# A change to a kernel

A Trainium2 kernel in raw Bass. Each change is traced through the code before it is run; then its result is given, and at the end why.

## The inputs

From the reference program:

~~~python
kernel_name = 'mk_flamingo_gated_d4_seqx_r8_242e2e'
~~~

The reference program's inputs, by name, type and shape:

~~~text
x: float32 [16, 64, 128]
ctx_1024: float32 [16, 64, 128]
fside_Bx16_0: float32 [16, 16]
mask_Bx1xSxS2_ff0: float32 [16, 1, 64, 64]
g_xattn: float32 [4]
g_ffn: float32 [4]
L0_xattn_Wq: float32 [128, 128]
L0_xattn_bq: float32 [128]
L0_xattn_Wk: float32 [128, 128]
L0_xattn_bk: float32 [128]
L0_xattn_Wv: float32 [128, 128]
L0_xattn_bv: float32 [128]
L0_ffn_W1: float32 [512, 128]
L0_ffn_b1: float32 [512]
L0_ffn_W2: float32 [128, 512]
L0_ffn_b2: float32 [128]
L0_ffn_scale: float32 []
L1_xattn_ln1_w: float32 [128]
L1_xattn_ln1_b: float32 [128]
L1_xattn_ln2_w: float32 [128]
L1_xattn_ln2_b: float32 [128]
L1_xattn_Wq: float32 [128, 1024]
L1_xattn_Wkv: float32 [128, 2048]
L1_xattn_Wout: float32 [1024, 128]
L1_ffn_clip_x: float32 [1]
L1_ffn_clip_down: float32 [1]
L1_ffn_w_gate: float32 [352, 128]
L1_ffn_w_up: float32 [352, 128]
L1_ffn_w_down: float32 [128, 352]
L2_xattn_wo_w: float32 [128, 128]
L2_xattn_wo_b: float32 [128]
L2_ffn_router_w: float32 [8, 128]
L2_ffn_gate_w: float32 [8, 352, 128]
L2_ffn_up_w: float32 [8, 352, 128]
L2_ffn_down_w: float32 [8, 128, 352]
L3_xattn_W_Q: float32 [128, 128]
L3_xattn_b_Q: float32 [128]
L3_xattn_W_K: float32 [128, 128]
L3_xattn_b_K: float32 [128]
L3_xattn_W_V: float32 [128, 128]
L3_xattn_b_V: float32 [128]
L3_xattn_W_O: float32 [128, 128]
L3_xattn_b_O: float32 [128]
L3_ffn_w1: float32 [8, 128, 512]
L3_ffn_b1: float32 [8, 512]
L3_ffn_w2: float32 [8, 512, 128]
L3_ffn_b2: float32 [8, 128]
L3_ffn_wr: float32 [128, 8]
L3_ffn_br: float32 [8]
~~~

## The kernel

This version passes the check below. Parts that the changes do not touch are left out, as marked.

~~~python
from contextlib import ExitStack
import concourse.bass as bass
from concourse import mybir
F32 = mybir.dt.float32
BF16 = mybir.dt.bfloat16
U32 = mybir.dt.uint32
I32 = mybir.dt.int32
ALU = mybir.AluOpType
ACT = mybir.ActivationFunctionType
AXX = mybir.AxisListType.X
RMAX = bass.bass_isa.ReduceOp.max
P = 128
B, S = 16, 64
NT = B * S // P
NTOK = B * S
NG, GT = 2, 512
TPG = GT // P
# ... lines 18 to 21 left out
EPS = 1e-5
# ... lines 23 to 41 left out
class Chain:
    def __init__(self, eng, sem, base=0):
        self.eng, self.sem, self.n, self.base = eng, sem, 0, base
    def __call__(self, ins):
        self.n += 1
        ins.then_inc(self.sem, 1)
        self.eng.wait_ge(self.sem, self.n + self.base)
PACK = [("ident", P), ("bdiag", P), ("hmask", NH), ("par", 2), ("erank", NE), ("gates", 8), ("lnw", 4), ("bq0", 1),
        ("bqk3", 2), ("clips", 2), ("lscale", 1), ("kmask", 4), ("qmask", 4), ("before", P), ("tileno", NSLOT)]
LNS = ["l0x", "ctx", "l0f", "l1a", "l1b", "l1f", "l2x", "l2f", "l3x", "l3f"]
TURNED = [n for n in LNS if n not in ("l1a", "l1f")]
def flamingo(nc, A, out):
    with ExitStack() as ctx:
        def sb(name, shape, dt=F32):
            return ctx.enter_context(nc.sbuf_tensor(name, shape, dt))
        def ps(name, shape, dt=F32):
            return ctx.enter_context(nc.psum_tensor(name, shape, dt))
        def sem(name):
            return ctx.enter_context(nc.semaphore(name))
        X = sb("X", [P, NT, P])
        C = sb("C", [P, NT, P])
        ctxT = sb("ctxT", [P, NTOK])
        packed = sb("packed", [P, sum(n for _, n in PACK)])
# ... lines 65 to 68 left out
        ident, bdiag, hmask, par, erank, gates, lnw, bq0, bqk3, clips, lscale, kmask, qmask, before, tileno = [place[n] for n, _ in PACK]
# ... lines 70 to 73 left out
        stats = sb("stats", [P, NT, 6])
        mean2 = sb("mean2", [P, NT])
        mean = sb("mean", [P, NT])
        diff = sb("diff", [P, NT])
        m2 = sb("m2", [P, NT])
        dd = sb("dd", [P, NT])
        var = sb("var", [P, NT])
        mhalf = sb("mhalf", [P, NT])
        rstd = sb("rstd", [P, NT])
        XN = sb("XN", [P, NT, P])
        XNT = sb("XNT", [P, NTOK])
        CT = sb("CT", [P, NTOK])
# ... lines 86 to 90 left out
        WALL = sb("WALL", [P, NE * sum(EXP2)])
# ... lines 92 to 157 left out
        SIL = sb("SIL", [P, 2, GT])
        TMP = sb("TMP", [P, NTOK])
# ... lines 160 to 165 left out
        mgT = CT[0:NE, :]
# ... lines 167 to 176 left out
        HB = flat[:, 2 * P:2 * P + 2 * GT].rearrange("p (r n) -> p r n", r=2)
        XST = sb("XST", [P, 2, P])
        YS = sb("YS", [P, 2, P])
        WST = sb("WST", [P, 2, sum(EXP2)])
# ... lines 181 to 183 left out
        pAB = ps("pAB", [P, 4, GT])
        pA, pB = pAB[:, 0:2, :], pAB[:, 2:4, :]
        pC = ps("pC", [P, 2, GT])
        pD = ps("pD", [P, GT])
        pE = ps("pE", [P, GT])
        pT = pE[:].bitcast(BF16)
        v_banks = [[pD[:], pC[:, 0, :], pC[:, 1, :], pA[:, 0, :]], [pD[:], pE[:], pA[:, 0, :], pA[:, 1, :]]]
        kv_banks = [pA[:, 0, :], pA[:, 1, :], pC[:, 0, :], pC[:, 1, :], pD, pE, pB[:, 0, :], pB[:, 1, :]]
        ld_x, ld_c, ld_c0, ld_ctx, ld_l0, ld_l0f, ld_l1, ld_l1f, ld_l2, ld_l3 = [
            sem("ld_" + n) for n in ("x", "context", "consts", "ctx", "l0", "l0f", "l1", "l1f", "l2", "l3")]
        cst = sem("cst")
        zeroed = sem("zeroed")
        tg_ready = sem("tg_ready")
        ln_bn, ln_ch, ln_var, ln_rstd, ln_xn, ln_tr, ln_T = [
            sem("ln_" + n) for n in ("bn", "ch", "var", "rstd", "xn", "tr", "T")]
# ... lines 199 to 202 left out
        a1 = {n: sem("a1_" + n) for n in ("q", "qmul", "qadd", "k", "kc", "v", "vc", "ct", "s", "sub", "exp", "ch",
                                          "norm", "tr", "et", "av", "ot", "o", "x")}
        f1 = {n: sem("f1_" + n) for n in ("wb", "wt", "wtc", "sd", "sb", "so", "amax", "all", "ex", "xq", "xt", "xtc",
                                          "gu", "silu", "h", "hamax", "hall", "hq", "o", "x")}
        names = ["v", "vc", "qk", "vs", "s", "sub", "exp", "ch", "rc", "tr", "et", "av", "on", "otr", "ot", "o", "x"]
# ... lines 208 to 217 left out
        def turn_of(k):
            return TURNED.index(LNS[k])
        ATT = [dict(s=ax[0], qall=XNT, kall=ctxT, wo=wo2, bo=bo2, scale=1.0, masked=True, free="read"),
               dict(s=ax[1], qall=QT, kall=KALL, wo=wo3, bo=bo3, scale=float(DK) ** -0.5, masked=False, free="sub")]
        MOE = [dict(cols=EXP2, nch=3), dict(cols=EXP3, nch=4)]
        @block.sync
        def _(sp):
            def load(dst, name, s):
                sp.dma_start(dst, A[name]).then_inc(s, 16)
            load(X[:], "x", ld_x)
# ... lines 228 to 232 left out
            load(C[:], "ctx", ld_c)
# ... lines 234 to 238 left out
            for dst, name in ((wq1, "wq1"), (wk1, "wk1"), (wv1, "wv1"), (wo1, "wo1"), (SH, "side")):
                load(dst[:], name, ld_l1)
# ... lines 241 to 246 left out
            for dst, name in ((wo2, "wo2"), (bo2, "bo2"), (amask, "amask"), (rt2, "rt2")):
                load(dst[:], name, ld_l2)
            for dst, name in ((wqk3, "wqk3"), (wv3, "wv3"), (bv3, "bv3"), (wo3, "wo3"), (bo3, "bo3"),
                              (rt3, "rt3"), (br3, "br3"), (b2_3, "b2_3")):
                load(dst[:], name, ld_l3)
# ... lines 252 to 255 left out
            for n, name in enumerate(("w2all", "w3all")):
# ... lines 257 to 261 left out
                width = NE * sum(MOE[n]["cols"])
# ... lines 263 to 284 left out
                send(NSLOT - 1, (NSLOT - 1) % 2)
            out_v = out.rearrange("b s d -> (b s) d").rearrange("(t p) d -> p t d", p=P)
            for g in range(NG):
                sp.wait_ge(fx["acc"], NG + g + 1)
                sp.dma_start(out_v[:, TPG * g:TPG * g + TPG, :], X[:, TPG * g:TPG * g + TPG, :]).then_inc(stored, 16)
            sp.wait_ge(stored, NG * 16)
        @block.gpsimd
        def _(pool):
            pool.memset(ones[:], 1.0).then_inc(cst, 1)
            pool.memset(mhalf[:], -0.5).then_inc(cst, 1)
            pool.memset(WR[:], 0.0).then_inc(zeroed, 1)
# ... lines 296 to 305 stand in the diff
            pool.memset(KM[:, 0, :], 0.0).then_inc(zeroed, 1)
            ln(3)
            ln(4)
            def shift(i):
                for h in range(2):
                    pool.wait_ge(a1["qmul"], i * 2 + h + 1)
                    if h == 0:
                        wait_past(pool, a1["s"], i)
                    qt = QT[:, h * 512:h * 512 + 512].rearrange("p (n q) -> p n q", q=S)
                    km = KALL[:, h * 512:h * 512 + 512].rearrange("p (n q) -> p n q", q=S)
                    for hp in range(4):
# ... lines 317 to 320 left out
            def context(i):
                wait_past(pool, a1["v"], i * 2)
                pool.tensor_copy(QS[:, 0, :], CT[:, bass.ds(i * P, P)]).then_inc(a1["ct"], 1)
            pool.wait_ge(ln_T, 2 * (turn_of(4) + 1))
# ... lines 325 to 330 left out
            ln(5)
# ... lines 332 to 337 left out
                wait_past(pool, s["s"], i - 1)
                pool.tensor_copy(QS[:, k, :], a["qall"][:, bass.ds(i * P, P)])
                pool.tensor_tensor(KM[:, k, 0:512].rearrange("p (b r s) -> p b r s", b=2, r=4),
                                   bc(a["kall"][:, bass.ds(i * P, P)].rearrange("p (b s) -> p b s", b=2), 2, 4),
                                   bc(bc(qmask, 2, S), 1, 2), ALU.mult).then_inc(s["qk"], 1)
                wait_past(pool, s["av"], i - 1)
                pool.tensor_copy(VS[:, k, :, :, :].rearrange("p b h n -> p (b h n)"),
                                 VALL[:].rearrange("p b h n -> p (b h n)")[:, bass.ds(i * 288, 288)]
                                 ).then_inc(s["vs"], 1)
            for n, a in enumerate(ATT):
                ln(6 + 2 * n)
# ... lines 349 to 358 stand in the diff
                ln(7 + 2 * n)
                if n == 0:
                    pool.wait_ge(fx["blank"], 32)
                pool.wait_ge(ln_xn, NT * (8 + 2 * n))
                pool.wait_ge(fx["slot"], n + 1)
                for t in range(NT):
                    pool.indirect_dma_start(xslots, bass.IndirectOffsetOnAxis(slot[:, t:t + 1], 0), XN[:, t, :], None
                                            ).then_inc(fx["sent"], 16)
                pool.wait_ge(fx["te"], n + 1)
                pool.wait_ge(fx["all"], 16 * (n + 1))
                first, second = MOE[n]["cols"]
# ... lines 370 to 377 left out
                with pool.Fori(0, (NSLOT - FIRST) // 2) as j:
                    for i in range(2):
                        weights(j * 2 + (FIRST + i), (FIRST + i) % 2)
                pool.wait_ge(fx["y0"], (n + 1) * 16 * ((NSLOT + 1) // 2))
                pool.wait_ge(fx["y1"], (n + 1) * 16 * (NSLOT // 2))
                for t in range(NT):
                    pool.indirect_dma_start(XN[:, t, :], None, yslots, bass.IndirectOffsetOnAxis(slot[:, t:t + 1], 0)
                                            ).then_inc(fx[f"g{t // TPG}"], 16)
        @block.scalar
        def _(act):
            act.preload_act_table(ACT.Exp)
# ... lines 389 to 400 stand in the diff
            act.preload_act_table(ACT.Sqrt)
            turned(0, XNT)
            act.wait_ge(a0["ss"], 1)
            act.activation(rn[:], ss[:], ACT.Sqrt).then_inc(a0["rn"], 1)
            act.preload_act_table(ACT.Gelu)
            act.wait_ge(ld_c0, 16)
            for g in range(NG):
                act.wait_ge(a0["q"], g + 1)
                act.activation(QT[:, g * GT:g * GT + GT], pB[:, g, :], ACT.Identity, bias=bq0).then_inc(a0["qc"], 1)
            turned(1, CT, lnw[:, 0:1], lnw[:, 1:2])
            turned(2, XNT)
            for n in range(NG * FF):
                g, c = n // FF, n % FF
                act.wait_ge(f0["h"], n + 1)
                act.activation(HT[:, c, g * GT:g * GT + GT], pA[:, n % 2, :], ACT.Gelu).then_inc(f0["gelu"], 1)
            act.preload_act_table(ACT.Exp)
            act.wait_ge(f1["wt"], 1)
            act.copy(WBT[:, 0:6, :].rearrange("p c n -> p (c n)"), pT[:, 0:768]).then_inc(f1["wtc"], 1)
            act.wait_ge(f1["wt"], 2)
            act.copy(WBT[:, 6:9, :].rearrange("p c n -> p (c n)"), pT[:, 0:384]).then_inc(f1["wtc"], 1)
            act.wait_ge(f1["sb"], 1)
            act.copy(sobc[:], pD[:, 0:P]).then_inc(f1["so"], 1)
            turned(4, XNT, lnw[:, 2:3], lnw[:, 3:4])
            km1 = KM[:].rearrange("p a n -> p (a n)")[:, 0:2048].rearrange("p (h b x s) -> p h b x s", h=HP, b=2, x=2)
            vm1 = VM[:].rearrange("p (b h n) -> p b h n", b=2, h=HP)
            def keys(i):
                for h in range(2):
                    act.wait_ge(a1["k"], i * 2 + h + 1)
                    for x in range(2):
                        r = slice(64 * x, 64 * x + 64)
                        last = act.copy(km1[r, 4 * h:4 * h + 4, :, x, :],
                                        pB[r, h, :].rearrange("p (h b s) -> p h b s", h=4, b=2))
                    last.then_inc(a1["kc"], 1)
            def values(i):
                for b in range(2):
                    act.wait_ge(a1["v"], i * 2 + b + 1)
                    for x in range(2):
                        r = slice(64 * x, 64 * x + 64)
                        last = act.copy(vm1[r, b, :, 64 * x:64 * x + 64],
                                        pB[r, b, :].rearrange("p (h d) -> p h d", h=HP))
                    last.then_inc(a1["vc"], 1)
            def exps(i):
                act.wait_ge(a1["sub"], i + 1)
                act.activation(E[:], E[:], ACT.Exp, scale=float(D1) ** -0.5).then_inc(a1["exp"], 1)
            def weights(i):
                for h in range(2):
                    act.wait_ge(a1["tr"], i * 2 + h + 1)
                    act.copy(ET[:, 4 * h:4 * h + 4, :].rearrange("p h q -> p (h q)"), pC[:, h, :]).then_inc(a1["et"], 1)
# ... lines 449 to 463 left out
            def values_of(n):
                s = ATT[n]["s"]
                for q in range(4):
                    act.wait_ge(s["v"], q + 1)
                    for w in range(2):
                        last = act.activation(
                            VALL[:, 4 * q:4 * q + 4, :, 8 * w:8 * w + 8].rearrange("p b h n -> p (b h) n"),
                            v_banks[n][q].rearrange("p (n w d) -> p n w d", w=2, d=DK)[:, :, w, :], ACT.Identity,
                            scale=par[:, w:w + 1])
# ... lines 473 to 475 left out
            act.activation(qs[:, 4:6], clips, ACT.Exp, scale=-1.0).then_inc(f1["ex"], 1)
            act.wait_ge(f1["xt"], 1)
            act.copy(XQT[:], pT).then_inc(f1["xtc"], 1)
            act.preload_act_table(ACT.Silu)
            for n in range(NG * 3):
# ... lines 481 to 484 left out
                act.activation(SIL[:, n % 2, :], pA[:, n % 2, :], ACT.Silu, scale=gsc[:, n % 3:n % 3 + 1]
                               ).then_inc(f1["silu"], 1)
            for n, a in enumerate(ATT):
                s = a["s"]
                turned(6 + 2 * n, XNT)
                act.preload_act_table(ACT.Exp)
                if n == 1:
                    act.wait_ge(ld_l3, 128)
                    for g in range(NG):
                        act.wait_ge(s["qk3"], 2 + g)
                        act.activation(QT[:, g * GT:g * GT + GT], pA[:, g, :], ACT.Identity, bias=bqk3[:, 0:1]
                                       ).then_inc(s["qk3c"], 1)
                def expx(i):
                    act.wait_ge(s["sub"], i + 1)
                    act.activation(E[:], E[:], ACT.Exp, scale=a["scale"]).then_inc(s["exp"], 1)
                def etx(i):
                    for h in range(2):
                        act.wait_ge(s["tr"], i * 2 + h + 1)
                        act.copy(ET[:, 4 * h:4 * h + 4, :].rearrange("p h q -> p (h q)"), pC[:, h, :]).then_inc(s["et"], 1)
                def otx(i):
                    act.wait_ge(s["otr"], i + 1)
                    act.copy(OT[:, 0, :], pE[:, 0:P]).then_inc(s["ot"], 1)
# ... lines 507 to 520 left out
                turned(7 + 2 * n, XNT)
                if n == 0:
# ... lines 523 to 525 left out
                    act.activation(KALL[:].rearrange("p (g n) -> p g n", g=NG), pB, ACT.Identity, bias=bqk3[:, 1:2]
                                   ).then_inc(ax[1]["qk3c"], 1)
                else:
# ... lines 529 to 531 left out
                    act.copy(mgT[:, 0:GT], pC[0:NE, 0, :]).then_inc(fx["mtc"], 1)
                    act.copy(mgT[:, GT:], pC[0:NE, 1, :]).then_inc(fx["mtc"], 1)
# ... lines 534 to 536 left out
                def weights(k, r):
                    e = act.value_load(te[0:1, bass.ds(k, 1)], min_val=0, max_val=NE - 1)
                    act.copy(WST[:, r, 0:first], WALL[:, bass.ds(e * wide, first)]).then_inc(fx["wa"], 1)
                def hidden(k, r):
# ... lines 541 to 544 left out
                    else:
                        act.wait_ge(fx["wd"], k + (NSLOT + 1))
                        wait_past(act, fx["dn"], k + (NSLOT - 1))
                        for c in range(4):
                            last = act.activation(HB[:, r, c * P:c * P + P], pA[:, r, c * P:c * P + P], ACT.Gelu,
                                                  bias=WST[:, r, wide - 4 + c:wide - 3 + c])
# ... lines 551 to 554 left out
                act.wait_ge(fx["all"], 16 * (n + 1))
                weights(0, 0)
                weights(1, 1)
                for k in range(FIRST):
                    hidden(k, k % 2)
                with act.Fori(0, (NSLOT - FIRST) // 2 - 1) as j:
                    for i in range(2):
                        hidden(j * 2 + (FIRST + i), (FIRST + i) % 2)
                for k in range(NSLOT - 2, NSLOT):
                    hidden(k, k % 2)
        @block.vector
        def _(dve):
# ... lines 567 to 607 stand in the diff
                dve.tensor_tensor(KV[:, t, :], kv_banks[t][:, 0:2 * P], bkv0[:], ALU.add).then_inc(a0["kvc"], 1)
            dve.wait_ge(ld_c0, 16)
            dve.tensor_copy(identb[:], ident)
            dve.wait_ge(tg_ready, 1)
            for x in range(2):
                half = slice(64 * x, 64 * x + 64)
                link(dve.tensor_scalar(gdiag[half], bdiag[half, half], TG[half, 0:1], None, ALU.mult))
            dve.wait_ge(a0["sq"], NT)
# ... lines 616 to 622 stand in the diff
            dve.tensor_tensor(na[:], ss[:, :, 0, :], nn[:], ALU.mult)
            link(dve.tensor_tensor(nb[:], ss[:, :, 1, :], nn[:], ALU.mult))
            link(dve.tensor_tensor(na[:], na[:], nb[:], ALU.mult))
            link(dve.tensor_scalar(na[:], na[:], -0.5, 1.5, ALU.mult, ALU.add))
            link(dve.tensor_tensor(nn[:], nn[:], na[:], ALU.mult))
            for q in range(2):
                kh = KV[:, 4 * q:4 * q + 4, 0:P].rearrange("p t (h d) -> p t h d", d=DK)
                dve.tensor_tensor(kh, kh, bc(nn[:, 4 * q:4 * q + 4, :], 3, DK), ALU.mult).then_inc(a0["kvn"], 1)
            dve.wait_ge(ld_c, 16)
            for t in range(NT):
                stat(t, C)
            for q in range(2):
                dve.wait_ge(a0["outer"], q + 1)
                pair = pA if q == 0 else pC[:]
# ... lines 637 to 658 stand in the diff
            for j, first in enumerate((1, 2, 9, 10)):
                last = dve.tensor_copy(FAC[:, j, :].rearrange("p (k b) -> p k b", k=4),
                                       byb[:, :, first:first + 7:2].rearrange("p b k -> p k b"))
            last.then_inc(f0["fac"], 1)
            dve.wait_ge(ld_l0f, 80)
            for g in range(NG):
                dve.wait_ge(f0["p"], g + 1)
                dve.scalar_tensor_tensor(PM[0:64, g * GT:g * GT + GT], pC[0:64, g, :], lscale[0:64],
                                         tokmask[0:64, g * GT:g * GT + GT], ALU.mult, ALU.mult).then_inc(f0["pm"], 1)
            dve.wait_ge(f0["e"], 1)
            dve.tensor_tensor(EM[0:64, :, :], bc(pD[0:64, 0:P], 1, 4), bc(kmask[0:64], 2, P), ALU.mult).then_inc(f0["em"], 1)
            for c in range(FF):
                half = slice(64 * (c % 2), 64 * (c % 2) + 64)
                even = pD[half, P:2 * P].rearrange("p (t c) -> p c t", c=4)
                last = dve.tensor_tensor(FM[half, c // 2, :].rearrange("p (k t) -> p k t", k=4),
                                         bc(even[:, c, :], 1, 4), bc(kmask[half], 2, 32), ALU.mult)
            last.then_inc(f0["em"], 1)
            link(dve.tensor_scalar(b2g[:], b2r[:], TG[:, 1:2], None, ALU.mult))
            dve.tensor_tensor(X[:], X[:], bc(b2g[:], 1, NT), ALU.add).then_inc(f0["b2"], 1)
            def masked(p):
                g, q = p // 2, p % 2
                dve.wait_ge(f0["g"], p + 1)
                dve.scalar_tensor_tensor(GM[:, q, g * GT:g * GT + GT], pB[:, p % 2, :], lscale,
                                         tokmask[:, g * GT:g * GT + GT], ALU.mult, ALU.mult).then_inc(f0["gm"], 1)
# ... lines 683 to 686 left out
            link(dve.tensor_copy(wam[:, 6:9], qs[:, 10:11].to_broadcast([P, 3])))
            link(dve.tensor_scalar(wsc[:], wam[:], 1e-30, 1.0 / QMAX, ALU.max, ALU.mult))
            link(dve.reciprocal(wrc[:], wsc[:]))
            masked(1)
            link(dve.tensor_tensor(WI, WR[:], bc(wrc[:], 2, P), ALU.mult))
            link(dve.tensor_scalar(WI, WI, QMAX, -QMAX - 1.0, ALU.min, ALU.max))
            masked(2)
            dve.tensor_scalar(WB[:], WI, ROUND, -ROUND, ALU.add, ALU.add).then_inc(f1["wb"], 1)
            dve.tensor_scalar(sdiag[:], ident, wsc[:, 6:7], None, ALU.mult).then_inc(f1["sd"], 1)
            masked(3)
            dve.wait_ge(f0["b2"], 1)
# ... lines 698 to 710 stand in the diff
                    if h == 0:
                        wait_past(dve, a1["qadd"], i * 2)
                    for hp in range(4):
                        sl = slice(2 * hp, 2 * hp + 2)
                        last = dve.tensor_tensor(
                            KALL[:, h * 512:h * 512 + 512].rearrange("p (n q) -> p n q", q=S)[:, sl, :],
                            pB[:, h, :].rearrange("p (n q) -> p n q", q=S)[:, sl, :],
                            bc(SC[:, 4 * h + hp, bass.ds(i * 2, 2)], 2, S), ALU.mult)
                    last.then_inc(a1["qmul"], 1)
            def largest(i):
                dve.wait_ge(a1["s"], i + 1)
                dve.tensor_reduce(mx[:], scores1, AXX, ALU.max).then_inc(a1["ch"], 1)
            def subtract(i):
                dve.wait_ge(a1["ch"], i * 3 + 1)
                wait_past(dve, a1["tr"], i * 2)
                dve.tensor_tensor(E[:], scores1, bc(mx[:], 2, S), ALU.subtract).then_inc(a1["sub"], 1)
            def normalise1(i):
                dve.wait_ge(a1["exp"], i + 1)
                ch = Chain(dve, a1["ch"], i * 3 + 1)
                ch(dve.tensor_reduce(sm[:], E[:], AXX, ALU.add))
                ch(dve.reciprocal(rc[:], sm[:]))
# ... lines 732 to 736 left out
            def residual1(i):
                dve.wait_ge(a1["o"], i + 1)
                xt = X[:, i, :]
                dve.scalar_tensor_tensor(xt, pD[:, 0:P], TG[:, 2:3], xt, ALU.mult, ALU.add).then_inc(a1["x"], 1)
            scores1 = pA.rearrange("p a (h s) -> p (a h) s", s=S)
            def step(i):
# ... lines 743 to 746 left out
                if within(i):
                    subtract(i)
                if within(i + 1):
                    queries(i + 1)
                if within(i):
                    normalise1(i)
                if within(i - 1):
                    attended(i - 1)
                if within(i - 2):
                    if isinstance(i, int):
                        dve.wait_ge(a1["x"], i - 1)
                    stat(i - 2, X)
            step(-1)
            step(0)
# ... lines 761 to 770 stand in the diff
            link(dve.tensor_scalar(qs[:, 4:6], qs[:, 4:6], 1.0, None, ALU.add))
            link(dve.reciprocal(qs[:, 6:8], qs[:, 4:6]))
            dve.wait_ge(f1["all"], 1)
            def quant_scale(largest, sig, scale, inverse):
                link(dve.tensor_scalar(scale, largest, sig, 1.0 / QMAX, ALU.mult, ALU.mult))
                link(dve.reciprocal(inverse, scale))
            quant_scale(qs[:, 1:2], qs[:, 6:7], qs[:, 2:3], qs[:, 3:4])
            link(dve.tensor_scalar(TMP[:], xn, qs[:, 3:4], QMAX, ALU.mult, ALU.min))
            link(dve.tensor_scalar(TMP[:], TMP[:], -QMAX - 1.0, ROUND, ALU.max, ALU.add))
            dve.tensor_scalar(XQ[:], TMP[:], ROUND, None, ALU.subtract).then_inc(f1["xq"], 1)
            dve.tensor_scalar(gsc[:], wsc[:, 0:6], qs[:, 2:3], None, ALU.mult).then_inc(f1["all"], 1)
            for n in range(NG * 3):
# ... lines 783 to 786 left out
                hf = HF[:, c, g * GT:g * GT + GT]
                dve.scalar_tensor_tensor(hf, pB[:, n % 2, :], gsc[:, 3 + c:4 + c], SIL[:, n % 2, :],
# ... lines 789 to 794 left out
            quant_scale(qs[:, 9:10], qs[:, 7:8], qs[:, 11:12], qs[:, 12:13])
            for c in range(3):
                hf = HF[:, c, :]
                link(dve.tensor_scalar(hf, hf, qs[:, 12:13], QMAX, ALU.mult, ALU.min))
                link(dve.tensor_scalar(hf, hf, -QMAX - 1.0, ROUND, ALU.max, ALU.add))
                dve.tensor_scalar(HQ[:, c, :], hf, ROUND, None, ALU.subtract).then_inc(f1["hq"], 1)
            link(dve.tensor_scalar(qs[:, 13:14], qs[:, 11:12], TG[:, 3:4], None, ALU.mult))
            dve.wait_ge(f1["so"], 1)
            for g in range(NG):
                dve.wait_ge(f1["o"], g + 1)
                tmp = TMP[:, g * GT:g * GT + GT]
# ... lines 806 to 818 stand in the diff
                def front(i):
                    dve.wait_ge(s["s"], i + 1)
                    wait_past(dve, s["sub"], i)
                    if a["masked"]:
                        dve.tensor_tensor(TMP[:].rearrange("p (g r s) -> p g r s", g=4, r=4), scores,
                                          bc(bc(amask[:, i, :], 1, 4), 1, 4), ALU.add).then_inc(s["read"], 1)
                        dve.wait_ge(s["read"], i + 1)
                        dve.tensor_reduce(mx[:], TMP[:].rearrange("p (h s) -> p h s", s=S), AXX, ALU.max
                                          ).then_inc(s["ch"], 1)
                    else:
                        dve.tensor_reduce(mx[:].rearrange("p (g r) -> p g r", g=4), scores, AXX, ALU.max
                                          ).then_inc(s["ch"], 1)
                def subtract(i):
                    dve.wait_ge(s["ch"], i + 1)
                    wait_past(dve, s["tr"], i * 2)
                    if a["masked"]:
                        dve.tensor_tensor(E[:], TMP[:].rearrange("p (h s) -> p h s", s=S), bc(mx[:], 2, S),
                                          ALU.subtract).then_inc(s["sub"], 1)
                    else:
                        dve.tensor_tensor(E[:].rearrange("p (g r) s -> p g r s", g=4), scores,
                                          bc(mx[:].rearrange("p (g r) -> p g r", g=4), 3, S), ALU.subtract
                                          ).then_inc(s["sub"], 1)
                def normalise(i):
                    dve.wait_ge(s["av"], i + 1)
                    ov = pC[:, 0, 0:HP * 18].rearrange("p (h n) -> p h n", h=HP)
                    ch = Chain(dve, s["rc"], i)
                    ch(dve.reciprocal(rc[:].rearrange("p (h x) -> p h x", x=2), ov[:, :, 16:18]))
# ... lines 846 to 848 left out
                def residualx(i):
                    dve.wait_ge(s["o"], i + 1)
                    xt = X[:, i, :]
# ... lines 852 to 860 left out
                def step(i):
                    if within(i):
                        front(i)
                    if within(i - 2):
                        residualx(i - 2)
                    if within(i):
                        subtract(i)
                    if within(i - 1):
                        normalise(i - 1)
                    if within(i - 2):
                        if isinstance(i, int):
                            dve.wait_ge(s["x"], (i - 1) * (2 if n == 0 else 1))
                        stat(i - 2, X)
                step(0)
# ... lines 875 to 883 stand in the diff
                link(dve.tensor_tensor(eq, lg[:], bc(l1st[:], 2, NE), ALU.is_equal))
                link(dve.tensor_tensor(eq, eq, bc(erank, 1, NT), ALU.mult))
                link(dve.tensor_reduce(gate3[:], eq, AXX, ALU.max))
                dve.tensor_tensor(eq, eq, bc(gate3[:], 2, NE), ALU.is_equal).then_inc(fx["eq"], 1)
                dve.wait_ge(fx["eq"], 2 * n + 1)
                link(dve.tensor_tensor(picks[:, 1, 4:, :], eq, picks[:, 0, 3:3 + NT, :], ALU.add))
                link(dve.tensor_tensor(picks[:, 2, 4:, :], picks[:, 1, 4:, :], picks[:, 1, 2:2 + NT, :], ALU.add))
                dve.tensor_tensor(picks[:, 1, 4:, :], picks[:, 2, 4:, :], picks[:, 2, 0:NT, :], ALU.add).then_inc(fx["eq"], 1)
                if n == 1:
                    link(dve.tensor_scalar(mg[:], eq, -3e38, None, ALU.mult))
                    link(dve.tensor_tensor(mg[:], mg[:], lg[:], ALU.add))
                    link(dve.tensor_reduce(gate3[:], mg[:], AXX, ALU.max))
                    dve.tensor_tensor(gate3[:], gate3[:], l1st[:], ALU.subtract).then_inc(fx["d"], 1)
# ... lines 897 to 904 left out
                link(dve.tensor_tensor(starts[:], ends[:, 1, 4:], ends[:, 0, 4:], ALU.subtract))
# ... lines 906 to 912 left out
                if n == 1:
# ... lines 914 to 918 left out
                    for g in range(NG):
                        dve.wait_ge(fx["b"], g + 1)
                        xg = X[:, TPG * g:TPG * g + TPG, :].rearrange("p t d -> p (t d)")
                        dve.tensor_tensor(xg, (pD, pE)[g][:], xg, ALU.add).then_inc(fx["b2"], 1)
# ... lines 923 to 927 left out
                def product(k, r):
                    dve.wait_ge(fx["act"], k + (n * NSLOT + 1))
                    wait_past(dve, fx["dn"], k + (n * NSLOT - 1))
                    dve.tensor_tensor(HB[:, r, 0:3 * P], pB[:, r, 0:3 * P], SIL[:, r, 0:3 * P], ALU.mult
# ... lines 932 to 948 left out
                        round_of(j * 2 + (FIRST + i), (FIRST + i) % 2)
                for k in range(NSLOT - 2, NSLOT):
                    round_of(k, k % 2)
                output(NSLOT - 1, (NSLOT - 1) % 2)
                for g in range(NG):
                    dve.wait_ge(fx[f"g{g}"], (n + 1) * 16 * TPG)
                    for t in range(TPG * g, TPG * g + TPG):
                        gt = TG[:, 5:6] if n == 0 else gate3[:, t:t + 1]
                        last = dve.scalar_tensor_tensor(X[:, t, :], XN[:, t, :], gt, X[:, t, :], ALU.mult, ALU.add)
                    last.then_inc(fx["acc"], 1)
                    if n == 0:
# ... lines 960 to 965 stand in the diff
                return pe.matmul(o, l, r, start=start, stop=stop, skip_group_check=True)
            def turn(k, src):
                for t in range(NT):
                    pe.wait_ge(ln_xn, NT * k + t + 1)
# ... lines 970 to 977 stand in the diff
                mm(kv_banks[t][:, 0:2 * P], ctxT[:, t * P:t * P + P], wkv0[:]).then_inc(a0["kv"], 1)
# ... lines 979 to 987 stand in the diff
                    pe.wait_ge(a0["kvn"], t // 4 + 1)
                pair = pA if t < 4 else pC
                for b in range(2):
                    q = slice(64 * b, 64 * b + 64)
                    for x in range(2):
                        h = slice(64 * x, 64 * x + 64)
                        ins = mm(pair[h, b, (t % 4) * 64:(t % 4) * 64 + 64], KV[q, t, h], KV[q, t, P + 64 * x:P + 64 * x + 64])
                if t % 4 == 3:
                    ins.then_inc(a0["outer"], 1)
            pe.wait_ge(a0["kvm"], 2)
            pe.wait_ge(a0["qc"], 2)
            for t in range(NT):
                for x in range(2):
                    h = slice(64 * x, 64 * x + 64)
# ... lines 1002 to 1005 left out
            turn(1, XN)
            turned(1)
            turn(2, XN)
            turned(2)
# ... lines 1010 to 1012 left out
            for g in range(NG):
                mm(pC[0:64, g, :], FAC[:, 1, :], XNT[:, g * GT:g * GT + GT]).then_inc(f0["p"], 1)
# ... lines 1015 to 1019 left out
            def hidden(n):
                g, c = n // FF, n % FF
                wait_past(pe, f0["gelu"], n - 1)
                sl = slice(g * GT, g * GT + GT)
                mm(pA[:, n % 2, :], w1_0[:, c * P:c * P + P], XNT[:, sl], stop=False)
                mm(pA[:, n % 2, :], EM[:, c, :], PM[:, sl], start=False).then_inc(f0["h"], 1)
            hidden(0)
            for n in range(NG * FF):
# ... lines 1028 to 1030 left out
                if n % 2:
                    pe.wait_ge(f0["gelu"], n + 1)
                    wait_past(pe, f0["gm"], n // 2 - 1)
                    sl = slice(g * GT, g * GT + GT)
                    mm(pB[0:64, n // 2 % 2, :], FAC[:, 3, :], HT[:, c - 1, sl])
                    mm(pB[64:128, n // 2 % 2, :], FAC[:, 3, :], HT[:, c, sl]).then_inc(f0["g"], 1)
            pe.wait_ge(f0["em"], 2)
            for t in range(NT):
# ... lines 1039 to 1041 left out
                tok = slice(t * P, t * P + P)
# ... lines 1043 to 1060 left out
            turn(4, TMP[:].rearrange("p (t d) -> p t d", t=NT))
            turned(4)
# ... lines 1063 to 1067 left out
            def project(i):
                for h in range(2):
# ... lines 1070 to 1073 left out
                    for c in range(4):
                        ins = mm(pB[:, h, c * P:c * P + P], wq1[:, (4 * h + c) * P:(4 * h + c) * P + P],
                                 XNT[:, bass.ds(i * P, P)])
                    ins.then_inc(a1["q"], 1)
                for h in range(2):
                    pe.wait_ge(a1["qmul"], i * 2 + h + 1)
                    for c in range(4):
                        ins = mm(pB[:, h, c * P:c * P + P], wk1[:, (4 * h + c) * P:(4 * h + c) * P + P],
                                 CT[:, bass.ds(i * P, P)])
# ... lines 1083 to 1092 left out
            def values(i):
                pe.wait_ge(a1["ct"], i + 1)
                for b in range(2):
# ... lines 1096 to 1099 left out
                    for x in range(2):
                        ins = mm(pB[64 * x:64 * x + 64, b, :], QS[:, 0, 64 * b:64 * b + 64], wv1[:, x, :])
# ... lines 1102 to 1165 left out
            for n in range(NG * 3):
                g, c = n // 3, n % 3
                wait_past(pe, f1["h"], n - 1)
                sl = slice(g * GT, g * GT + GT)
                mm(pA[:, n % 2, :], WBT[:, c, :], XQT[:, sl])
                mm(pB[:, n % 2, :], WBT[:, 3 + c, :], XQT[:, sl]).then_inc(f1["gu"], 1)
            pe.wait_ge(f1["hq"], 3)
            for t in range(NT):
                for c in range(3):
                    ins = mm(pC[:, t // 4, (t % 4) * P:(t % 4) * P + P], HQ[:, c, t * P:t * P + P], WBT[:, 6 + c, :],
                             start=(c == 0), stop=(c == 2))
                if t % 4 == 3:
                    ins.then_inc(f1["o"], 1)
# ... lines 1179 to 1189 stand in the diff
                    pe.wait_ge(s["qk"], i + 1)
                    wait_past(pe, s[a["free"]], i)
                    for q in range(4):
                        rows = slice(32 * q, 32 * q + 32)
                        for b in range(2):
                            ins = mm(pAB[64 * b:64 * b + 64, q, 0:256], QS[rows, k, 64 * b:64 * b + 64],
                                     KM[rows, k, b * 256:b * 256 + 256])
                    ins.then_inc(s["s"], 1)
                def turn_output(i):
                    pe.wait_ge(s["on"], i + 1)
                    wait_past(pe, s["ot"], i)
                    pe.transpose(pE[:, 0:P], O[:].rearrange("p h d -> p (h d)"), ident).then_inc(s["otr"], 1)
# ... lines 1202 to 1220 left out
                            ins = mm(pC[64 * b:64 * b + 64, 0, hp * 18:hp * 18 + 18], ET[:, hp, 64 * b:64 * b + 64],
                                     VS[:, k, b, hp, :])
                    ins.then_inc(s["av"], 1)
                def step(i, k):
                    if within(i):
                        score(i, k)
                    if within(i - 2):
                        turn_output(i - 2)
                    if within(i - 1):
                        transpose(i - 1)
                    if within(i - 2):
                        output(i - 2)
                    if within(i - 1):
                        attend(i - 1, 1 - k)
                step(0, 0)
                step(1, 1)
                with pe.Fori(1, NT // 2) as j:
                    step(j * 2, 0)
                    step(j * 2 + 1, 1)
# ... lines 1240 to 1247 stand in the diff
                        ins = mm(o, ones[0:1, :], br3[:], start=False)
                ins.then_inc(fx["lg"], 1)
                pe.wait_ge(fx["eq"], 2 * n + 1)
                mm(pC[:, 1, 0:NT * NE], before, eq.rearrange("p t e -> p (t e)"), stop=False)
                pe.wait_ge(fx["eq"], 2 * n + 2)
                mm(pC[:, 1, 0:(NT + 1) * NE], ones[:], picks[:, 1, 3:4 + NT, :].rearrange("p t e -> p (t e)"),
                   start=False).then_inc(fx["lg"], 1)
                if n == 0:
                    pe.wait_ge(ld_l3, 128)
                    values_of(1)
                    for g in range(NG):
                        ins = mm(pB[:, g, :], wqk3[:, 1, :], ctxT[:, g * GT:g * GT + GT])
# ... lines 1260 to 1280 left out
                def up(k, r):
# ... lines 1282 to 1287 left out
                    for a in range(2 - n):
                        for c in range(nch):
                            ins = mm((pA, pB)[a][:, r, c * P:c * P + P],
# ... lines 1291 to 1315 left out
def kernel(**inputs):
# ... lines 1317 to 1334 left out
    small = {
# ... lines 1336 to 1343 left out
        "lnw": np.stack([v["L1_xattn_ln1_w"], v["L1_xattn_ln1_b"], v["L1_xattn_ln2_w"], v["L1_xattn_ln2_b"]], 1),
# ... lines 1345 to 1385 left out
~~~

## The check

Each version is built for the chip and then run in the instruction-level simulator with its race detector on. The run must end, and the outputs must be finite and agree with the reference within bounds. A version can fail by a data race, a semaphore race, a deadlock, NaN or inf, wrong values, a read of memory that it has not written, or a refusal by the build. The simulator fills memory that was never written with NaN and refuses most reads of bytes that still belong to an earlier tile.

## Change 1, to the kernel above

~~~diff
--- before.py
+++ after.py
@@ -296,10 +296,12 @@
             pool.memset(VM[:], 0.0).then_inc(zeroed, 1)
             pool.memset(zeros, 0.0).then_inc(zeroed, 1)
             def ln(k):
-                pool.wait_ge(ln_var, k + 1)
-                if k == 0:
-                    pool.wait_ge(cst, 2)
-                pool.tensor_tensor(rstd[:], var[:], mhalf[:, 0:NT], ALU.pow).then_inc(ln_rstd, 1)
+                for h in range(2):
+                    pool.wait_ge(ln_var, 2 * k + h + 1)
+                    if k == 0:
+                        pool.wait_ge(cst, 2)
+                    half = slice(TPG * h, TPG * h + TPG)
+                    pool.tensor_tensor(rstd[:, half], var[:, half], mhalf[:, 0:TPG], ALU.pow).then_inc(ln_rstd, 1)
             for k in range(3):
                 ln(k)
             pool.wait_ge(f0["o"], 2)
@@ -349,10 +351,11 @@
                 s = a["s"]
                 if n == 1:
                     pool.wait_ge(s["qk3c"], 3)
-                pool.wait_ge(ln_T, 2 * (turn_of(6 + 2 * n) + 1))
+                pool.wait_ge(ln_T, 2 * turn_of(6 + 2 * n) + 1)
                 pool.wait_ge(s["vc"], 4)
                 prep(a, 0, 0)
                 prep(a, 1, 1)
+                pool.wait_ge(ln_T, 2 * (turn_of(6 + 2 * n) + 1))
                 with pool.Fori(1, NT // 2) as j:
                     for k in range(2):
                         prep(a, j * 2 + k, k)
@@ -389,12 +392,13 @@
             act.wait_ge(ld_c0, 16)
             act.activation(TG[:], gates, ACT.Tanh).then_inc(tg_ready, 1)
             def turned(k, dst, w=None, b=None):
-                t = turn_of(k)
-                act.wait_ge(ln_tr, 2 * t + 1)
-                if w is None:
-                    act.copy(dst[:, 0:GT], pB[:, 0, :]).then_inc(ln_T, 1)
-                else:
-                    act.activation(dst[:, 0:GT], pB[:, 0, :], ACT.Identity, scale=w, bias=b).then_inc(ln_T, 1)
+                for h in range(2):
+                    half = slice(h * GT, h * GT + GT)
+                    act.wait_ge(ln_tr, 2 * turn_of(k) + h + 1)
+                    if w is None:
+                        act.copy(dst[:, half], pB[:, h, :]).then_inc(ln_T, 1)
+                    else:
+                        act.activation(dst[:, half], pB[:, h, :], ACT.Identity, scale=w, bias=b).then_inc(ln_T, 1)
             for t in range(NT):
                 act.wait_ge(a0["kvc"], t + 1)
                 act.activation(SQ[:, t, :], KV[:, t, :], ACT.Square).then_inc(a0["sq"], 1)
@@ -567,41 +571,36 @@
             link = Chain(dve, dch)
             def stat(t, src):
                 dve.bn_stats(stats[:, t, :], src[:, t, :]).then_inc(ln_bn, 1)
-            def moments(k):
-                dve.wait_ge(ln_bn, NT * (k + 1))
-                ch = Chain(dve, ln_ch, 3 * k)
-                dve.tensor_tensor(mean2[:], stats[:, :, 1], stats[:, :, 4], ALU.add)
-                dve.tensor_tensor(m2[:], stats[:, :, 2], stats[:, :, 5], ALU.add)
-                ch(dve.tensor_tensor(diff[:], stats[:, :, 1], stats[:, :, 4], ALU.subtract))
-                dve.tensor_scalar(mean[:], mean2[:], 0.5, None, ALU.mult)
-                ch(dve.scalar_tensor_tensor(dd[:], diff[:], 0.25, diff[:], ALU.mult, ALU.mult))
-                ch(dve.tensor_scalar(m2[:], m2[:], 1.0 / P, EPS, ALU.mult, ALU.add))
-                dve.tensor_tensor(var[:], m2[:], dd[:], ALU.add).then_inc(ln_var, 1)
-            def normal(k, src, dst):
-                dve.wait_ge(ln_rstd, k + 1)
-                for t in range(NT):
+            def moments(k, h):
+                v = slice(TPG * h, TPG * h + TPG)
+                dve.wait_ge(ln_bn, NT * k + TPG * (h + 1))
+                ch = Chain(dve, ln_ch, 3 * (2 * k + h))
+                dve.tensor_tensor(mean2[:, v], stats[:, v, 1], stats[:, v, 4], ALU.add)
+                dve.tensor_tensor(m2[:, v], stats[:, v, 2], stats[:, v, 5], ALU.add)
+                ch(dve.tensor_tensor(diff[:, v], stats[:, v, 1], stats[:, v, 4], ALU.subtract))
+                dve.tensor_scalar(mean[:, v], mean2[:, v], 0.5, None, ALU.mult)
+                ch(dve.scalar_tensor_tensor(dd[:, v], diff[:, v], 0.25, diff[:, v], ALU.mult, ALU.mult))
+                ch(dve.tensor_scalar(m2[:, v], m2[:, v], 1.0 / P, EPS, ALU.mult, ALU.add))
+                dve.tensor_tensor(var[:, v], m2[:, v], dd[:, v], ALU.add).then_inc(ln_var, 1)
+            def normal(k, h, src, dst):
+                earlier = sum(name in TURNED for name in LNS[:k])
+                if earlier:
+                    dve.wait_ge(ln_tr, 2 * earlier - 1 + h)
+                dve.wait_ge(ln_rstd, 2 * k + h + 1)
+                for t in range(TPG * h, TPG * h + TPG):
                     dve.tensor_scalar(dst[:, t, :], src[:, t, :], mean[:, t:t + 1], rstd[:, t:t + 1],
                                       ALU.subtract, ALU.mult).then_inc(ln_xn, 1)
-            def ln(k, src, dst, turned=None, w=None, b=None):
-                moments(k)
-                normal(k, src, dst)
-                if turned is not None:
-                    leave(k, turned, w, b)
-                else:
-                    dve.wait_ge(ln_xn, NT * (k + 1))
-            def leave(k, turned, w=None, b=None):
-                dve.wait_ge(ln_tr, 2 * turn_of(k) + 2)
-                if w is None:
-                    dve.tensor_copy(turned[:, GT:], pB[:, 1, :]).then_inc(ln_T, 1)
-                else:
-                    dve.tensor_scalar(turned[:, GT:], pB[:, 1, :], w, b, ALU.mult, ALU.add).then_inc(ln_T, 1)
             dve.wait_ge(ld_x, 16)
-            for t in range(NT):
+            for t in range(TPG):
                 stat(t, X)
-            moments(0)
+            moments(0, 0)
+            for t in range(TPG, NT):
+                stat(t, X)
+            normal(0, 0, X, XN)
+            moments(0, 1)
             link(dve.memset(ends[:], 0.0))
             link(dve.memset(picks[:], 0.0))
-            normal(0, X, XN)
+            normal(0, 1, X, XN)
             dve.wait_ge(ld_l0, 32)
             for t in range(NT):
                 dve.wait_ge(a0["kv"], t + 1)
@@ -616,7 +615,6 @@
             link(dve.tensor_reduce(ss[:].rearrange("p t k h -> p (t k h)"), SQ.rearrange("p t (h d) -> p (t h) d", d=DK),
                                    AXX, ALU.add))
             dve.tensor_scalar(ss[:], ss[:], 1e-24, None, ALU.max).then_inc(a0["ss"], 1)
-            leave(0, XNT)
             dve.wait_ge(a0["rn"], 1)
             link(dve.tensor_tensor(nn[:], rn[:, :, 0, :], rn[:, :, 1, :], ALU.mult))
             link(dve.reciprocal(nn[:], nn[:]))
@@ -637,22 +635,27 @@
                 dve.tensor_tensor(KVM[:, 4 * q:4 * q + 4, :, :].rearrange("p t b n -> p b t n"),
                                   pair[:, :, 0:2 * P].rearrange("p b (t n) -> p b t n", t=4),
                                   bc(bc(gdiag[:], 1, 4), 1, 2), ALU.mult).then_inc(a0["kvm"], 1)
-            moments(1)
-            normal(1, C, XN)
-            def residual(g, s, add):
+            moments(1, 0)
+            moments(1, 1)
+            normal(1, 0, C, XN)
+            normal(1, 1, C, XN)
+            def residual(g, s, add, k):
                 add(X[:, TPG * g:TPG * g + TPG, :].rearrange("p t d -> p (t d)")).then_inc(s, 1)
                 dve.wait_ge(s, g + 1)
                 for t in range(TPG * g, TPG * g + TPG):
                     stat(t, X)
+                moments(k, g)
             for x in range(2):
                 dve.wait_ge(a0["o"], 2)
                 xh = X[:, :, 64 * x:64 * x + 64]
                 dve.tensor_tensor(xh, pC[:, x, :].rearrange("p (t d) -> p t d", t=NT), xh, ALU.add).then_inc(a0["x"], 1)
             dve.wait_ge(a0["x"], 2)
-            for t in range(NT):
-                stat(t, X)
-            leave(1, CT, lnw[:, 0:1], lnw[:, 1:2])
-            ln(2, X, XN, XNT)
+            for h in range(2):
+                for t in range(TPG * h, TPG * h + TPG):
+                    stat(t, X)
+                moments(2, h)
+            normal(2, 0, X, XN)
+            normal(2, 1, X, XN)
             dve.wait_ge(ln_T, 2 * (turn_of(2) + 1))
             byb = XNT[:].rearrange("p (b s) -> p b s", b=B)
             dve.memset(PM[64:65, :], 1.0).then_inc(f0["ones"], 1)
@@ -698,13 +701,18 @@
             for g in range(NG):
                 dve.wait_ge(f0["o"], g + 1)
                 residual(g, f0["x"], lambda xg: dve.scalar_tensor_tensor(xg, pC[:, g, :], TG[:, 1:2], xg,
-                                                                         ALU.mult, ALU.add))
+                                                                         ALU.mult, ALU.add), 3)
             dve.wait_ge(ld_l1, 80)
             dve.tensor_scalar(SC[:], SH[:], 1.0, None, ALU.add)
-            ln(3, X, XN)
-            for t in range(NT):
-                stat(t, XN)
-            ln(4, XN, TMP[:].rearrange("p (t d) -> p t d", t=NT), XNT, lnw[:, 2:3], lnw[:, 3:4])
+            XM = TMP[:].rearrange("p (t d) -> p t d", t=NT)
+            for h in range(2):
+                normal(3, h, X, XN)
+                dve.wait_ge(ln_xn, NT * 3 + TPG * (h + 1))
+                for t in range(TPG * h, TPG * h + TPG):
+                    stat(t, XN)
+                moments(4, h)
+            for h in range(2):
+                normal(4, h, XN, XM)
             def queries(i):
                 for h in range(2):
                     dve.wait_ge(a1["q"], i * 2 + h + 1)
@@ -761,10 +769,14 @@
             step(1)
             with dve.Fori(2, NT - 1) as i:
                 step(i)
+            moments(5, 0)
             step(NT - 1)
+            normal(5, 0, X, XN)
             step(NT)
             step(NT + 1)
-            ln(5, X, XN)
+            moments(5, 1)
+            normal(5, 1, X, XN)
+            dve.wait_ge(ln_xn, NT * 6)
             xn = XN[:].rearrange("p t d -> p (t d)")
             dve.tensor_reduce(qs[:, 0:1], xn, AXX, ALU.max, apply_absolute_value=True).then_inc(f1["amax"], 1)
             dve.wait_ge(f1["ex"], 1)
@@ -806,13 +818,14 @@
                 link(dve.scalar_tensor_tensor(tmp.rearrange("p (t d) -> p t d", t=TPG),
                                               pC[:, g, :].rearrange("p (t d) -> p t d", t=TPG), qs[:, 13:14],
                                               bc(sobc[:], 1, TPG), ALU.mult, ALU.mult))
-                residual(g, f1["x"], lambda xg: dve.tensor_tensor(xg, xg, tmp, ALU.add))
+                residual(g, f1["x"], lambda xg: dve.tensor_tensor(xg, xg, tmp, ALU.add), 6)
             for n, a in enumerate(ATT):
                 s = a["s"]
                 if n == 0:
                     dve.tensor_copy(VALL[:].rearrange("p b h n -> p (b h) n")[:, :, 16:18], bc(par, 1, B * HP)
                                     ).then_inc(s["vones"], 1)
-                ln(6 + 2 * n, X, XN, XNT)
+                normal(6 + 2 * n, 0, X, XN)
+                normal(6 + 2 * n, 1, X, XN)
                 if n == 1:
                     link(dve.tensor_scalar(b2g[:], bo3[:], TG[:, 6:7], None, ALU.mult))
                     link(dve.tensor_tensor(X[:], X[:], bc(b2g[:], 1, NT), ALU.add))
@@ -875,9 +888,12 @@
                 step(1)
                 with dve.Fori(2, NT) as i:
                     step(i)
+                moments(7 + 2 * n, 0)
                 step(NT)
+                normal(7 + 2 * n, 0, X, XN)
                 step(NT + 1)
-                ln(7 + 2 * n, X, XN, XNT)
+                moments(7 + 2 * n, 1)
+                normal(7 + 2 * n, 1, X, XN)
                 dve.wait_ge(fx["lg"], 2 * n + 1)
                 link(dve.tensor_copy(lg[:].rearrange("p t e -> p (t e)"), pC[:, 0, 0:NT * NE]))
                 link(dve.tensor_reduce(l1st[:], lg[:], AXX, ALU.max))
@@ -960,6 +976,7 @@
                         dve.wait_ge(fx["acc"], g + 1)
                         for t in range(TPG * g, TPG * g + TPG):
                             stat(t, X)
+                        moments(8, g)
         @block.tensor
         def _(pe):
             def mm(o, l, r, start=True, stop=True):
@@ -970,8 +987,8 @@
                     ins = pe.transpose(pB[:, t // 4, (t % 4) * P:(t % 4) * P + P], src[:, t, :], ident)
                     if t % 4 == 3:
                         ins.then_inc(ln_tr, 1)
-            def turned(k):
-                pe.wait_ge(ln_T, 2 * (turn_of(k) + 1))
+            def turned(k, h=1):
+                pe.wait_ge(ln_T, 2 * turn_of(k) + h + 1)
             pe.wait_ge(ld_ctx, 32)
             pe.wait_ge(cst, 1)
             for t in range(NT):
@@ -979,9 +996,9 @@
             pe.wait_ge(ld_c0, 16)
             pe.wait_ge(a0["kvc"], NT)
             turn(0, XN)
-            turned(0)
             pe.wait_ge(ld_l0, 32)
             for g in range(NG):
+                turned(0, 1)
                 mm(pB[:, g, :], wq0[:], XNT[:, g * GT:g * GT + GT]).then_inc(a0["q"], 1)
             for t in range(NT):
                 if t % 4 == 0:
@@ -1179,11 +1196,11 @@
             for n, a in enumerate(ATT):
                 s = a["s"]
                 turn(6 + 2 * n, XN)
-                turned(6 + 2 * n)
                 if n == 0:
                     pe.wait_ge(ld_l2, 64)
                 else:
                     for g in range(NG):
+                        turned(8, g)
                         mm(pA[:, g, :], wqk3[:, 0, :], XNT[:, g * GT:g * GT + GT]).then_inc(s["qk3"], 1)
                 ev = E[:].rearrange("p (h x) s -> p h (x s)", x=2)
                 def score(i, k):
@@ -1240,8 +1257,9 @@
                 step(NT, 0)
                 step(NT + 1, 1)
                 turn(7 + 2 * n, XN)
-                turned(7 + 2 * n)
                 for t in range(NT):
+                    if t % TPG == 0:
+                        turned(7 + 2 * n, t // TPG)
                     o = pC[:, 0, t * NE:t * NE + NE]
                     ins = mm(o, XNT[:, t * P:t * P + P], (rt2 if n == 0 else rt3)[:], stop=(n == 0))
                     if n == 1:
~~~

### Trace

1. The diff, hunk by hunk.
   - Pool `ln(k)`: two `pow` ops per k on column halves of `rstd`, `var`, `mhalf`; `ln_var` and `ln_rstd` now step twice per k.
   - Pool attention: `prep(a,0,0)` and `prep(a,1,1)` wait only for `ln_T` at `2 * turn_of + 1`; the full wait follows them.
   - ACT `turned`: copies both banks `pB[:,0,:]` and `pB[:,1,:]` into halves of `dst`.
   - DVE: `moments(k,h)` and `normal(k,h,..)`; `leave` and `ln` removed; `normal` gains an `ln_tr` wait; `ln_ch` base becomes `3 * (2k + h)`.
   - DVE call sites: k=0 to 9 split, with `moments(5,0)`, `normal(5,0)`, `moments(7+2n,0)` and `normal(7+2n,0)` moved among the attention steps.
   - `residual` gains k and calls `moments(k, g)`; `moments(8, g)` is added after `acc`.
   - PE: `turned(k, h=1)`; `turned(0)` moves into the q loop; `turned(6 + 2 * n)` is removed, with `turned(8, g)` added only for n=1; `turned(7 + 2 * n)` is split by half.

2. Do the `ln_var`, `ln_rstd` and `ln_ch` counts agree? For k=0 the Pool waits 1 and 2. For k=5 it waits 11 and 12. For k=9 it waits 19 and 20. DVE runs the moments in the order (0,0), (0,1), (1,0), and so on to (9,1), each with one `ln_var` increment and three chained ones. Base 3*(2k+h) gives 0, 3, ..., 57. `normal` waits `2k+h+1`, which is exactly its half's `pow`. The counts hold.

3. Does `moments(5, 0)` have its statistics? `Fori(2, NT - 1)` runs i=2..6, and `stat(i - 2)` gives tiles 0..4. `ln_bn` reaches 45 and the wait is 5*8+4=44. The op reads tiles 0..3. For k=7, `Fori(2, NT)` covers tiles 0..5, so `ln_bn` reaches 62 against a wait of 60. Both are closed by these counts.

4. Can a half of `mean` or `rstd` be replaced while still in use? In the k=3/k=4 loop, `normal(3,0)` reads columns 0:4, then `ln_xn >= 28` is waited before `moments(4,0)` writes them. The Pool's `ln(4)` h=0 writes `rstd` 0:4 only after `ln_var >= 9`, behind that wait. `normal(3,1)` reads columns 4:8 and waits `ln_rstd >= 8`. For k=2, `moments(2,0)` comes behind `normal(1,..)` and several waits. The halves are disjoint, and no overlap shows.

5. Is XN overwritten before PE has transposed it? For k=1 `earlier` is 1 and the waits are `ln_tr` 1 and 2. For k=3 and k=4 it is 3, giving 5 and 6. For k=5 it is 4, giving 7 and 8. For k=7 it is 5, giving 9 and 10. For k=9 it is 7, giving 13 and 14. Each names the same half of the last transpose. Nothing printed in layer 1 attention reads XN, although some aliases stand in left-out lines.

6. Could the early `normal(5,0)` deadlock? It follows `step(7)`, which needs `a1["s"] >= 8`, hence the Pool's `shift(7)`. The Pool's `context(7)` wants values only up to tile 6, and the attended output of tile 6 in the same DVE step already needs those. `ln(5)` can then run. Similarly `normal(7,0)` stands behind `step(8)`, whose `normalise(7)` waits for `av >= 8`, so all preps are finished. No cycle is visible.

7. Does the first transpose keep pB safe? After `turn(0, XN)`, `turned(0, 1)` waits `ln_T >= 2`, which is after ACT has read both pB banks. Only then does `mm(pB[:, g, :], wq0[:], ...)` write. For k=7 and k=9 the logits go to `pC[:, 0, ...]`, and `turned(.., t // TPG)` guards XNT tile 0 by half 0 and tile 4 by half 1. For k=7, pB is written afterwards, behind the h=1 wait. These places hold.

8. What replaces the removed `turned(6 + 2 * n)`? For n=1 the loop `turned(8, g)` ends with g=1, so both ACT copies are finished before any score. For n=0 the branch only does `pe.wait_ge(ld_l2, 64)`, with no `ln_T` wait. The next PE work is `step(0, 0)`, i.e. `score(0, 0)`.

9. What does `score(0,0)` wait for? It has `pe.wait_ge(s["qk"], i + 1)`, i.e. 1, and `wait_past(pe, s[a["free"]], i)`, which at i=0 has no earlier tile to wait for. It then writes `pAB[64 * b:64 * b + 64, q, 0:256]` for q=0..3. Since `pB = pAB[:, 2:4, :]`, q=2 is `pB[:,0]` and q=3 is `pB[:,1]`, columns 0:256 on all 128 partitions.

10. Who may still read `pB[:,1]`? `turn(6, XN)` put tiles 4..7 there. ACT `turned(6, XNT)` reads it at h=1 with `act.copy(dst[:, half], pB[:, h, :])`, raising `ln_T` from 9 to 10, since `turn_of(6)` is 4. Formerly PE waited for 10, and so did the Pool before `prep`.

11. Does `s["qk"] >= 1` imply `ln_T >= 10`? `prep(a, 0, 0)` is now issued behind `pool.wait_ge(ln_T, 2 * turn_of(6 + 2 * n) + 1)`, i.e. 9, plus `s["vc"] >= 4`. The wait for 10 stands after `prep(a, 1, 1)`. The increment that releases `score(0,0)` is on the multiply of prep 0. That multiply depends on ACT's h=0 copy, and nothing in it depends on the h=1 copy.

12. Might another edge order them? PE's `ln_tr` increment of 10 comes before the ACT read; it does not follow that read. `vc` counts copies out of `v_banks[0]`, which ACT issues before `turned(6, XNT)`. The three tile-0 gates on PE are `ld_l2`, `qk` and the transposes' own `ln_xn`, and none is raised by the ACT h=1 copy. The ACT read of `pB[:,1]` and the PE write at q=3 are therefore unordered. The Trainium skill's PSUM page says a TensorE write and a ScalarE read in the same bank and quadrant at once raise a collision, and that the hardware does not arbitrate.

13. Does bank q=2 share the fault? `pB[:,0]` was read by ACT's h=0 copy, and `ln_T >= 9` covers it. Only q=3 is exposed, on tile 0. XNT itself is safe, because preps 0 and 1 read tiles 0 and 1, inside columns 0:512.

14. Weighing. The counting, the early statistics and the XN reuse close. The one open hazard is the second bank of the k=6 transpose: the PE wait was dropped and the Pool wait loosened in the same change. The ACT copy may often finish before the Pool's two ops in real time, which would keep the values right, but no semaphore establishes it. The missing order exists on every run, and a race detector that follows semaphores should report it at the first score of layer 2. The forecast is a data race on PSUM.

Verdict before the run: it fails with a data race (chance of passing: 7 in 100).

### Result

The version failed with a data race.

~~~text
PsumBankConflict: PSUM bank conflict (core 0): PE WRITE(pAB) and the earlier Activation READ(pAB) both use PSUM bank 3, partitions 0-31, and nothing orders them: the earlier instruction is Activation instruction #137 and engine PE is only synchronized with Activation instructions through #136.
Prior Instruction I-1062 : ACT TensorCopy wait:S[ln_tr]>=10 out=[dt.float32@XNT_set+512:[[1024, 128], [1, 512]]] in=[dt.float32@pAB_set+1536:[[2048, 128], [1, 512]]]  update:S[ln_T]++1
Current Instruction I-3539 :  PE Matmult out=[dt.float32@pAB_set+1536:[[2048, 64], [1, 256]]] in=[dt.float32@KM_set+393216:[[4096, 32], [1, 256]], dt.float32@QS_set+24576:[[256, 32], [1, 64]]] start_tensor_calc=True stop_tensor_calc=True tile_size=(32, 64) tile_position=(96, 0) 
~~~

## Trying a fix

Steps 8 to 12 found it: I-1062 is `turned(6, XNT)` at h=1, reading bank 3, which is `pB[:, 1, :]`. I-3539 is `score(0, 0)` at q=3, rows 96 to 127. PE needs `ln_T` at 10 back, since its synchronisation stops at Activation #136. The n=1 branch already has it.

~~~diff
--- before.py
+++ after.py
@@ -1199,4 +1199,5 @@
                 if n == 0:
                     pe.wait_ge(ld_l2, 64)
+                    turned(6)
                 else:
                     for g in range(NG):
~~~

`turned(6)` waits for `ln_T` at 10, raised when ACT has read the second half, so every score write to bank 3 follows that read. ACT needs only the transposes already issued, so no cycle arises, and the early Pool preps keep their looser wait. No count or buffer changes. The remaining risk is a later ordering fault in the split norms of k=7 to 9 that this stop hid; the printed counts there agree. Chance of passing: 86 in 100.

The patched version passed the check.

The run confirms that PE's wait for `ln_T` at 10 orders the score matmuls after ACT's second-half read; the patched version was not run on a chip. The patch cures the fault. It gives up the overlap of `score(0, 0)` with that copy, though q=0 to 2 do not touch bank 3, while Pool's early `prep` calls stay. No run tested the other hunks alone.

## Why change 1 failed

Deciding rule, from the message: an access to a PSUM bank and partition quadrant must be ordered after the other engine's earlier access to the same bank and quadrant. The passing kernel had this through PE's removed wait for both halves (there DVE's `leave` read the bank). The PSUM page says a TensorE write overlapping a ScalarE read in one bank and quadrant raises `PSUM_COLLISION` and can give wrong data, so a chip is exposed if timing overlaps (not run).

The trace in hindsight. The forecast was right. Steps 8 to 12 decided it, and the message confirms the pair.

Step 13 is false in "Only q=3 is exposed, on tile 0": `score(1, 1)` also writes q=3, released by the `qk` of `prep(a, 1, 1)`, which also precedes Pool's wait for 10, and its other printed wait, on `read`, names no ACT copy. The message names only tile 0's first matmul into bank 3 (q=3, b=0).

Steps 6, 9 and 12 lean on left-out lines, among them `wait_past`, `within`, part of `shift`, all of `attended`, and the Pool lines that call `shift` and `context` (`context` itself is printed whole). The first failure does not settle the deadlock doubt in step 6 for `normal(7,0)`, but the patched version's pass, which keeps those hunks, does for the simulator.

To carry over. When a wait for a whole buffer is split into halves, list every bank and buffer the old wait also protected. Here PE's removed `ln_T` wait guarded the transpose banks against the score matmuls, while the half-wait left on Pool covered only ACT's first-half copy: the columns of `XNT` that its first tiles read, and bank 2 (`pB[:, 0, :]`), but not bank 3.
